# A change to a kernel

A Trainium2 kernel in raw Bass. Each change is traced through the code before it is run; then its result is given, and at the end why.

## The inputs

The reference program's inputs, by name, type and shape:

~~~text
L0_attn_hidden_states: float32 [2, 2048, 128]
L0_attn_Wq: float32 [128, 128]
L0_attn_bq: float32 [128]
L0_attn_Wk: float32 [128, 128]
L0_attn_bk: float32 [128]
L0_attn_Wv: float32 [128, 128]
L0_attn_bv: float32 [128]
L0_attn_Wo: float32 [128, 128]
L0_attn_bo: float32 [128]
L0_attn_Wtq: float32 [2, 128]
L0_attn_btq: float32 [2]
L0_attn_Wfq: float32 [128, 2]
L0_attn_bfq: float32 [128]
L0_ffn_router_w: float32 [16, 128]
L0_ffn_bias: float32 [16]
L0_ffn_gate_w: float32 [16, 128, 128]
L0_ffn_up_w: float32 [16, 128, 128]
L0_ffn_down_w: float32 [16, 128, 128]
L0_ffn_sh_gate_w: float32 [128, 256]
L0_ffn_sh_up_w: float32 [128, 256]
L0_ffn_sh_down_w: float32 [256, 128]
L0_c: float32 [2, 128]
L0_wmod: float32 [128, 768]
~~~

## The kernel

This version passes the check below. Parts that the changes do not touch are left out, as marked.

~~~python
from contextlib import ExitStack
import numpy as np
import concourse.bass as bass
from concourse import mybir
F32 = mybir.dt.float32
BF16 = mybir.dt.bfloat16
F16 = mybir.dt.float16
U32 = mybir.dt.uint32
ALU = mybir.AluOpType
ACT = mybir.ActivationFunctionType
X = mybir.AxisListType.X
P = 128
NB = 2
N = 2048
BLK = N // P
W = 512
CH = N // W
PER = W // P
E = 16
NS = 2
EX = E + NS
GRP = 4
EPG = E // GRP
TOP = 4
SCALE = 2.5
EPS = 1e-5
NEAR = 0.25
WEDGE = 2.4417243e-4
HUGE = float(2.0 ** 90)
HUGER = float(2.0 ** 110)
FEAT = 27
TINY = 1e-30
QK_UP = 16.0
H_UP = 32.0
W_UP = 64.0
G_UP = 32.0
ROWS = 3
PIECE = EX // 2
STEPS = EX * CH
HELD = 4
STATS = 0
NORM = STATS + CH
QUERIES = 9
POSITIONS = 10
FEATURES = 17
SPREAD = 19
VALUES = {21: (0,), 22: (1,), 23: (2,), 24: (3,)}
BASE = 18
PIECES = 25
CHUNKS_ROW = [i // PER + 1 for i in range(BLK)]
CHUNKS_BEFORE = [sum(CHUNKS_ROW[:i]) for i in range(BLK + 1)]
NCH = CHUNKS_BEFORE[BLK]
CHUNKS = [(i, c) for i in range(BLK) for c in range(CHUNKS_ROW[i])]
EXP_AT = {n + CHUNKS_ROW[i]: n for n, (i, c) in enumerate(CHUNKS)}
TURN_AT = {n + CHUNKS_ROW[i] + 1: n for n, (i, c) in enumerate(CHUNKS)}
RISE_AT = {CHUNKS_BEFORE[i - ROWS + 1] + CHUNKS_ROW[i - ROWS]: i for i in range(ROWS, BLK)}
MEASURES_AT = {0: [2]}
for slot, i in RISE_AT.items():
    for c in range(CHUNKS_ROW[i]):
        MEASURES_AT.setdefault(slot + c, []).append(CHUNKS_BEFORE[i] + c)
PRODUCT_AT = {slot + 1: n for slot, n in TURN_AT.items()}
FINISH_AT = {slot + 1: CHUNKS[n][0] for slot, n in PRODUCT_AT.items() if CHUNKS[n][1] == CHUNKS_ROW[CHUNKS[n][0]] - 1}
SLOTS = max(FINISH_AT) + 1
ROOT_AT = {slot: i // PER for slot, i in FINISH_AT.items() if i % PER == PER - 1}
NORM_AT = {slot + 2: g for slot, g in ROOT_AT.items() if g < CH - 1}
SHIFT_AT = {slot + 1: g for slot, g in NORM_AT.items()}
SPLIT_AT = {slot + 1: g for slot, g in SHIFT_AT.items()}
BASE_PARTS = 3
BASE_AT = {first + every * n: (g, n) for g, first, every in ((1, 0, 1), (2, 8, 2), (3, 20, 2)) for n in range(BASE_PARTS)}
THIRD = PIECE // 3
WEIGHTS_AT = {first + n: (1 + lot, n) for lot, first in enumerate((3, 13, 25)) for n in range(3)}
PROJECTIONS = (((0, 5), (4, 3), (5, 7), (1, 5), (6, 7), (2, 5), (7, 7), (3, 5)),
               tuple((m, m % 2) for m in range(2 * CH)))
LATE_PROJECTIONS = {0: (4, 5), 1: (6,), 2: (7,)}
LATE_VALUES = {0: 1, 1: 2, 2: 3}
EARLY = (0, (CH - 1) * PER)
LAST = ((CH - 1) * PER, BLK)
ROUTE_PARTS = 6
FINE = 2
POOL_FROM = CHUNKS_BEFORE[14]
LOGITS_AT = max(SPLIT_AT) + 1
ROUTE_AT = {SLOTS - 4 - ROUTE_PARTS + n: n for n in range(ROUTE_PARTS)}
COMB_AT = {SLOTS - CH + 1 + n: n for n in range(CH - 1)}
HELD_WEIGHTS = 3
DOWN_PIECE = PER
DOWN_PIECES = -(-EX // DOWN_PIECE)
DOWN_AT = CHUNKS_BEFORE[BLK] + 1
ADDS = E + 1
LATE_STEPS = 5 + ROUTE_PARTS
SPREAD_PARTS = {6 + 4 * n: n for n in range(FINE * ROUTE_PARTS)}
LATE_END = max(SPREAD_PARTS) + 1
class Chain:
    def __init__(self, engine, semaphore):
        self.engine, self.semaphore, self.n = engine, semaphore, 0
    def step(self, instruction):
        instruction.then_inc(self.semaphore, 1)
        self.n += 1
    def settle(self):
        self.engine.wait_ge(self.semaphore, self.n)
def build(nc, hs, Wq, bq, Wk, bk, Wv, bv, Wo, bo, Wtq, btq, Wfq, bfq, router_w, router_b,
          gate_w, up_w, down_w, sh_gate_w, sh_up_w, sh_down_w, cvec, wmod, out):
    ctx = ExitStack()
    shares = nc.dram_tensor("shares", (E, N), F32, kind="Internal").ap()
    with ctx:
        def sb(name, shape, dt=F32):
            return ctx.enter_context(nc.sbuf_tensor(name, shape, dt))
        def sem(name):
            return ctx.enter_context(nc.semaphore(name))
        bank = [ctx.enter_context(nc.psum_tensor(f"bank{i}", [P, W], F32)) for i in range(8)]
# ... lines 110 to 197 left out
        norm_ready = sem("norm_ready"); norm_turned = sem("norm_turned"); h_ready = sem("h_ready")
# ... lines 199 to 206 left out
        spread_ready = [sem(f"spread_ready{n}") for n in range(2)]
        dist_made = sem("dist_made"); dist_used = sem("dist_used")
        scores_made = sem("scores_made"); scores_masked = sem("scores_masked")
        rise_ready = sem("rise_ready")
        dx_ready = sem("dx_ready")
        measure_ready = sem("measure_ready")
        max_ready = sem("max_ready"); probs_ready = sem("probs_ready")
        probs_turned = sem("probs_turned"); turned_copied = sem("turned_copied")
        turned_used = sem("turned_used"); row_ready = sem("row_ready")
        logits_made = sem("logits_made"); sig_ready = sem("sig_ready")
        comb_ready = sem("comb_ready"); comb_turned = sem("comb_turned"); comb_copied = sem("comb_copied")
# ... lines 218 to 222 left out
        hidden_ready = sem("hidden_ready"); silu_weighted = sem("silu_weighted"); act_ready = sem("act_ready")
        y_copied = sem("y_copied"); y_turned = sem("y_turned")
        expert_added = sem("expert_added"); out_ready = sem("out_ready"); stored = sem("stored")
        block = ctx.enter_context(nc.Block())
        def batch_view(t):
            return t.rearrange("b (n p) d -> p (b n) d", p=P)
        def run(first, inputs, attention, step, late, finish=None):
            first()
            for n in range(SLOTS):
                if finish:
                    finish(0, n)
                attention(0, n)
            for s in range(NB * STEPS + 3):
                b, t = divmod(s, STEPS)
                if finish and b + 1 < NB and 0 <= t - PIECES < SLOTS:
                    finish(b + 1, t - PIECES)
                step(s)
                if b < NB and t < (LATE_STEPS if b + 1 < NB else LATE_END):
                    late(b, t)
                if b + 1 < NB:
                    n = t - PIECES
                    if n < 0:
                        inputs(b + 1, t)
                    if 0 <= n < SLOTS:
                        attention(b + 1, n)
        def ring(b, which, n):
            first, second = ((0, 3), (1, 4), (2, 5), (7, 6))[which]
            return bank[second if b == 0 and n % 2 else first]
        def by_pool(b, m):
            return b > 0 or m >= POOL_FROM
        def pooled(b, m):
            return b * NCH + m - POOL_FROM + 1
        def gate_bank(s):
            return bank[((3, 5) if smooth(s) else (3, 2))[s % 2]]
        def up_bank(s):
            return bank[4 if smooth(s) else (4, 5)[s % 2]]
        def adds_before(d):
            n = d - (NB - 1) * STEPS
            return ADDS * (n // EX) + min(n % EX, E)
        def down_bank(s):
            return bank[6 if smooth(s) else adds_before(s) % 2]
        def down_piece(q):
            lot = slice(q * DOWN_PIECE, min((q + 1) * DOWN_PIECE, EX))
            held = dx[:, q % 2, 0:(lot.stop - lot.start) * P].rearrange("p (e d) -> p e d", d=P)
            return lot, held
        def norm_bank(which, g):
            if which == 0:
                return bank[g % 2]
            return bank[7 if g == CH - 1 else 2]
        def value_bank(b, g):
            return bank[(6 if g else 4) if b == 0 else g % 2]
        def root(b, what, g=0):
            if b == 0:
                return {"norm": 1 + g, "unit": CH + 1, "deviation": CH + 2, "mix": CH + 3 + g}[what]
            return 2 * CH + 2 + {"norm": 1, "unit": 2, "deviation": 3, "mix": 4 + g}[what]
        def xn_block(which, g, k):
            return xn[:, (g if which == 0 else g % 2) * PER + k, :]
        def turned_features(n):
            return (frT, flT)[n // 2][:, (n % 2) * 8 * P:(n % 2 + 1) * 8 * P]
        FEAT_BANK = ((2, 0, 1, 6), (2, 0, 1, 2))
        def spread_bank(b, g):
            return bank[(2, 6)[g % 2] if b == 0 else 2]
        def behind(b):
            return 2 if b == 0 else 1
        def smooth(s):
            return s < (NB - 1) * STEPS
        def ends_chunk(s, lag):
            return s >= lag and (s - lag) % EX == EX - 1
        @block.sync
        def _(sp):
            for g in range(CH):
                lot = slice(g * PER, (g + 1) * PER)
                sp.dma_start(x[:, lot, :], batch_view(hs)[:, lot, :]).then_inc(x_loaded[g], 16)
            for dst, src in ((wo, Wo), (wv, Wv), (rw, router_w)):
                sp.dma_start(dst[:, :], src).then_inc(mats_loaded, 16)
            sp.dma_start(wfq[:, :], Wfq).then_inc(cols_loaded, 16)
            for n, src in enumerate((bq, bk, bv, bo, bfq)):
                sp.dma_start(cols[:, n:n + 1], src.rearrange("(d o) -> d o", o=1)).then_inc(cols_loaded, 16)
            for dst, src in ((btq_bc, btq), (rb_bc, router_b)):
                sp.dma_start(dst[:, :], src.rearrange("(o d) -> o d", o=1).broadcast_to([P, dst.shape[1]]))\
                  .then_inc(cols_loaded, 16)
            for n in range(4):
                routed, shared = ((gate_w.rearrange("e d f -> d e f"), sh_gate_w.rearrange("d (s f) -> d s f", s=NS)),
                                  (up_w.rearrange("e d f -> d e f"), sh_up_w.rearrange("d (s f) -> d s f", s=NS))
                                  )[n // 2]
                if n == 2:
                    sp.dma_start(x[:, BLK:, :], batch_view(hs)[:, BLK:NB * BLK, :]).then_inc(next_loaded, 16)
                    sp.dma_start(wd[:, 0:E, :], down_w.rearrange("e f d -> f e d")).then_inc(wd_loaded, 16)
                    sp.dma_start(wd[:, E:EX, :], sh_down_w.rearrange("(s f) d -> f s d", s=NS)).then_inc(wd_loaded, 16)
                if n >= 2:
                    sp.wait_ge(stage_used, n - 1)
                dst = stage[:, n % 2, :, :]
                if n % 2 == 0:
                    sp.dma_start(dst, routed[:, 0:PIECE, :]).then_inc(stage_loaded[0], 16)
                else:
                    sp.dma_start(dst[:, 0:E - PIECE, :], routed[:, PIECE:E, :]).then_inc(stage_loaded[1], 16)
                    sp.dma_start(dst[:, E - PIECE:PIECE, :], shared).then_inc(stage_loaded[1], 16)
            def store_shares(c):
                sp.wait_ge(comb_copied, c + 1)
                sp.dma_start(shares[:, c * W:(c + 1) * W], combT[:, c % 2, :]).then_inc(comb_stored[c], 16)
            def store_result(f):
                if f < (NB - 1) * CH:
                    sp.wait_ge(out_ready, f + 1)
                else:
                    sp.wait_ge(expert_added, ADDS * (f - (NB - 1) * CH + 1))
                sp.dma_start(batch_view(out)[:, f * PER:(f + 1) * PER, :],
                             x[:, f * PER:(f + 1) * PER, :]).then_inc(stored, 16)
# ... lines 330 to 348 left out
        def _(pool):
# ... lines 350 to 387 left out
            def power(dst, src, exponent, count):
                pool.wait_ge(root_asked, count)
                pool.tensor_tensor(dst, src, exponent, ALU.pow).then_inc(root_ready, 1)
            def norm_root(lot, count):
                pool.wait_ge(root_asked, count)
                chain.step(pool.tensor_tensor(rs[:, lot], ve[:, lot], minus_half[:, lot], ALU.pow)); chain.settle()
                pool.tensor_tensor(nmr[:, lot], mneg[:, lot], rs[:, lot], ALU.mult).then_inc(root_ready, 1)
            def split(n, third):
# ... lines 396 to 404 left out
                if third == 2:
                    chain.settle()
                    last.then_inc(stage_used, 1)
                else:
                    chain.step(last)
            def base(b, g, part_of):
# ... lines 411 to 416 left out
                def spread(n):
                    return terms[:, b, n:n + 1, :].broadcast_to([P, PER, P])
                if part_of == 0:
                    chain.step(pool.tensor_tensor(held, held, spread(3), ALU.mult)); chain.settle()
# ... lines 421 to 430 left out
            def measure(b, m):
                i, c = CHUNKS[m]
                w = min(W, (i + 1) * P - c * W)
                pool.wait_ge(dx_ready, pooled(b, m))
                o = row[:, i % ROWS, c * W:c * W + w]
                pool.tensor_tensor(o, o, dx[:, pooled(b, m) % 2, 0:w], ALU.subtract).then_inc(measure_ready, 1)
            def first():
                for g in range(CH):
                    norm_root(slice(g * PER, (g + 1) * PER), root(0, "norm", g))
                for third in range(3):
                    split(0, third)
                power(runit[:, :], nrm[:, :], minus_half[:, :], root(0, "unit"))
                power(sdv[:, :], var[:, :], half[:, :], root(0, "deviation"))
                pool.wait_ge(feat_ready, 1)
                for part_of in range(BASE_PARTS):
                    base(0, 0, part_of)
# ... lines 447 to 459 left out
            def attention(b, n):
                for m in MEASURES_AT.get(n, ()):
                    if by_pool(b, m):
                        measure(b, m)
                if n in ROOT_AT:
                    lot = slice(ROOT_AT[n] * PER, (ROOT_AT[n] + 1) * PER)
                    norm_root(lot, root(b, "mix", ROOT_AT[n]))
                if n in BASE_AT:
                    base(b, *BASE_AT[n])
                if b == 0 and n in WEIGHTS_AT:
                    split(*WEIGHTS_AT[n])
            def weigh(s):
                e = s % EX
                n = E * (s // EX) + e
                if e >= E:
                    return
                pool.wait_ge(hidden_ready, s + 1)
                pool.wait_ge(weight_loaded[n % HELD_WEIGHTS], 16 * (n // HELD_WEIGHTS + 1))
                if s >= 2:
                    pool.wait_ge(act_ready, s - 1)
                pool.tensor_tensor(sw[:, s % 2, :], hid[:, s % 2, :], wb[:, n % HELD_WEIGHTS, :], ALU.mult)\
                    .then_inc(silu_weighted, 1)
            def step(s):
                if s == 0:
                    weigh(0)
                if smooth(s + 1):
                    weigh(s + 1)
                n = s - (NB - 1) * STEPS
                if 0 <= n < STEPS:
                    pool.wait_ge(act_high, n + 1)
                    if n >= HELD:
                        pool.wait_ge(down_made, s - HELD + 1)
                    pool.tensor_tensor(gp[:, n % HELD, 1, :], act_g[:, s % 2, :], gp[:, n % HELD, 0, :], ALU.subtract)\
                        .then_inc(act_split, 1)
            def late(b, t):
                pass
            run(first, inputs, attention, step, late)
        @block.scalar
        def _(act):
# ... lines 499 to 503 left out
            act.activation(sc2[:, :], c2[:, :], ACT.Silu).then_inc(set_act, 1)
            def shift(b, which, g):
                act.wait_ge(norm_turned, 2 * CH * b + which * CH + g + 1)
                src = norm_bank(which, g)
                act.activation(hT[:, g * W:(g + 1) * W], src[:, :], ACT.Identity,
                               bias=md[:, 3 * which, b:b + 1], scale=md[:, 3 * which + 1, b:b + 1])\
                   .then_inc(h_ready, 1)
            def layer_norm(b, which, g):
                act.wait_ge(root_ready, root(b, ("norm", "mix")[which], g))
                if which or b:
                    act.wait_ge(norm_turned, 2 * CH * b + which * CH + g - 1)
                for k in range(PER):
                    i = g * PER + k
                    act.activation(xn_block(which, g, k), x[:, b * BLK + i, :], ACT.Identity,
                                   bias=nmr[:, i:i + 1], scale=rs[:, i:i + 1]).then_inc(norm_ready, 1)
            def rise(b, m):
# ... lines 520 to 522 left out
                if i >= ROWS:
                    act.wait_ge(probs_turned, NCH * b + CHUNKS_BEFORE[i - ROWS] + min(c + 1, CHUNKS_ROW[i - ROWS]))
                act.activation(row[:, i % ROWS, lot], yb[:, lot], ACT.Abs, bias=nyi[:, i:i + 1]).then_inc(rise_ready, 1)
                if by_pool(b, m):
                    if pooled(b, m) > 2:
                        act.wait_ge(measure_ready, pooled(b, m) - 2)
                    act.wait_ge(rise_ready, NCH * b + m + 1)
                    act.activation(dx[:, pooled(b, m) % 2, 0:w], xb[:, lot], ACT.Identity, bias=nxi[:, i:i + 1])\
                       .then_inc(dx_ready, 1)
            def mixture_input(b, g):
                shift(b, 1, g)
                act.wait_ge(h_ready, 2 * CH * b + CH + g + 1)
                if b:
                    act.wait_ge(up_made, STEPS * (b - 1) + EX * (g + 1))
                lot = slice(g * W, (g + 1) * W)
                act.mul(h2[:, 0, lot], hT[:, lot], H_UP).then_inc(mix_high, 1)
            def project_high(b, p):
                m, at = PROJECTIONS[b][p]
                act.wait_ge(q_made, 2 * CH * b + p + 1)
                act.activation((qT, kT)[m // CH][:, 0, m % CH * W:(m % CH + 1) * W], bank[at][:, :],
                               ACT.Identity, bias=colu[:, m // CH:m // CH + 1]).then_inc(high_ready, 1)
            def value(b, g):
                act.wait_ge(v_made, CH * b + g + 1)
                act.copy(v[:, g * PER:(g + 1) * PER, :], value_bank(b, g)[:, :]).then_inc(v_ready, 1)
            def copy_features(b, n):
                act.wait_ge(feat_turned, 4 * b + n + 1)
                act.copy(turned_features(n), bank[FEAT_BANK[b][n]][0:FEAT, :].bitcast(BF16))\
                   .then_inc(feat_copied[0], 1)
            def copy_spread(b, g):
                act.wait_ge(spread_made[1], CH * b + g + 1)
                act.copy(yb[:, g * W:(g + 1) * W], bank[g % 2][:, :]).then_inc(spread_ready[1], 1)
            def first_rises(b):
                for m in range(2):
                    act.wait_ge(spread_ready[m], CH * (b + 1))
                for m in range(2):
                    rise(b, m)
            def first():
                for g in range(CH):
                    layer_norm(0, 0, g)
# ... lines 562 to 599 left out
            def attention(b, n):
                if b == 0 and n in LATE_PROJECTIONS:
                    for p in LATE_PROJECTIONS[n]:
                        project_high(b, p)
                    value(b, LATE_VALUES[n])
                if n in TURN_AT:
                    m = TURN_AT[n]
                    i, g = CHUNKS[m]
                    w = min(W, (i + 1) * P - g * W)
                    act.wait_ge(probs_turned, NCH * b + m + 1)
                    if m >= 2:
                        act.wait_ge(turned_used, NCH * b + m - 1)
                    act.copy(ptr[:, m % 2, 0:w], ring(b, 2, m)[:, 0:w]).then_inc(turned_copied, 1)
                if n in EXP_AT:
                    m = EXP_AT[n]
                    i, c = CHUNKS[m]
                    lot = slice(c * W, min((c + 1) * W, (i + 1) * P))
                    act.wait_ge(max_ready, BLK * b + i + 1)
                    act.activation(row[:, i % ROWS, lot], row[:, i % ROWS, lot], ACT.Exp, bias=nmx[:, i:i + 1],
                                   accum_out=rsum[:, i, c:c + 1]).then_inc(probs_ready, 1)
                for m in MEASURES_AT.get(n, ()):
                    rise(b, m)
                if n in NORM_AT:
                    layer_norm(b, 1, NORM_AT[n])
                if n in SHIFT_AT:
                    mixture_input(b, SHIFT_AT[n])
                if n == LOGITS_AT:
                    sigmoid(b, EARLY, bank[2], 0)
                if 0 <= n - DOWN_AT < DOWN_PIECES and b + 1 == NB:
                    q = n - DOWN_AT
                    lot, held = down_piece(q)
                    act.wait_ge(probs_turned, NCH * b + CHUNKS_BEFORE[BLK - 1])
                    act.wait_ge(wd_scaled, q + 1)
                    act.copy(wd_high[:, lot, :], held).then_inc(wd_high_ready, 1)
            def sigmoid(b, lot, src, n):
                act.wait_ge(logits_made, 2 * b + n + 1)
                act.activation(sig[:, lot[0]:lot[1], :], src[:, 0:(lot[1] - lot[0]) * E], ACT.Tanh,
                               scale=0.5 / (H_UP * W_UP)).then_inc(sig_ready, 1)
            def late(b, t):
                if t == 0:
                    layer_norm(b, 1, CH - 1)
                if t == 1:
                    mixture_input(b, CH - 1)
                if t == 3:
                    sigmoid(b, LAST, bank[7], 1)
            def silu(s):
                act.wait_ge(gate_made, s + 1)
                if s >= 2:
                    if smooth(s - 2):
                        act.wait_ge(hidden_ready, s - 1)
                    else:
                        act.wait_ge(act_ready, s - 1)
                func, half_of = (ACT.Tanh, 0.5) if smooth(s) else (ACT.Silu, 1.0)
                act.activation(sg[:, s % 2, :], gate_bank(s)[:, :], func, scale=half_of / (H_UP * W_UP))\
                   .then_inc(silu_ready, 1)
# ... lines 655 to 677 left out
        def _(pe):
# ... lines 679 to 682 left out
            def modulation(js, dst):
                for n, j in enumerate(js):
                    last = mm(dst[:, NB * n:NB * (n + 1)], wm[:, j * P:(j + 1) * P], sc[:, :], start=True, stop=True)
                return last
            pe.wait_ge(mod_loaded, 32)
            pe.wait_ge(set_dve, 1)
            modulation((0, 1), bank[5]).then_inc(set_pe, 1)
            modulation((2, 3, 4, 5), bank[7])
            def pair(out_bank, weights, data, start=True, stop=True):
                mm(out_bank, weights[0], data[0], start=start, stop=False)
                mm(out_bank, weights[0], data[1], start=False, stop=False)
                return mm(out_bank, weights[1], data[0], start=False, stop=stop)
            def turn_norm(b, which, g):
                if which == 0 and g >= 2:
                    pe.wait_ge(h_ready, 2 * CH * b + g - 1)
                pe.wait_ge(norm_ready, 2 * BLK * b + which * BLK + (g + 1) * PER)
                dst = norm_bank(which, g)
                for k in range(PER):
                    last = pe.transpose(dst[:, k * P:(k + 1) * P], xn_block(which, g, k), ident[:, :])
                last.then_inc(norm_turned, 1)
            def token_positions(b, g):
                pe.wait_ge(h_ready, 2 * CH * b + g + 1)
                for i in range(g * PER, (g + 1) * PER):
                    last = mm(bank[2][:, 2 * i:2 * i + 2], hT[:, i * P:(i + 1) * P], tqT[:, :],
                              start=True, stop=True)
                if g == CH - 1:
                    last.then_inc(pos_ready, 1)
            def sum_parts(b, n):
                pe.wait_ge(part_ready, 2 * b + n + 1)
                src = (part, mpart)[n]
                mm(bank[2][:, 0:src.shape[1]], ones[:, :], src[:, :], start=True, stop=True).then_inc(part_summed, 1)
            def project(b, p):
                m, at = PROJECTIONS[b][p]
                before = [k for k in range(p) if PROJECTIONS[b][k][1] == at]
                if before:
                    pe.wait_ge(q_ready, 2 * CH * b + before[-1] + 1)
                mm(bank[at][:, :], wT[:, m // CH, :], hT[:, m % CH * W:(m % CH + 1) * W],
                   start=True, stop=True).then_inc(q_made, 1)
            def value(b, g):
                if g >= 2:
                    pe.wait_ge(v_ready, CH * b + g - (1 if b else 0))
                for j, i in enumerate(range(g * PER, (g + 1) * PER)):
                    last = mm(value_bank(b, g)[:, j * P:(j + 1) * P], hT[:, i * P:(i + 1) * P], vh[:, b, :],
                              start=True, stop=True)
                last.then_inc(v_made, 1)
            def turn_features(b, n):
                for j in range(8):
                    last = pe.transpose(bank[FEAT_BANK[b][n]][0:FEAT, :].bitcast(BF16)[:, j * P:(j + 1) * P],
                                        (fr, fl)[n // 2][:, (n % 2) * 8 + j, :], identb[:, :])
                last.then_inc(feat_turned, 1)
            def spread(b, g):
                lot = frT[:, g * W:(g + 1) * W]
                if g >= 2:
                    pe.wait_ge(spread_ready[1], CH * b + g - 1)
                mm(bank[g % 2][:, :], sely[:, :], lot, start=True, stop=True).then_inc(spread_made[1], 1)
                back = 2 if b == 0 else 1
                if g >= back:
                    pe.wait_ge(spread_ready[0], CH * b + g - back + 1)
                mm(spread_bank(b, g)[:, :], selx[:, :], lot, start=True, stop=True).then_inc(spread_made[0], 1)
            def spread_columns(n, at):
                mm(bank[at][:, :], ones[:, :], diag[:, n * PER:(n + 1) * PER, :].rearrange("p n d -> p (n d)"),
                   start=True, stop=True).then_inc(cols_made, 1)
            def turn_weights_in():
                pe.wait_ge(mats_loaded, 16 * 6)
                pe.transpose(bank[3][:, 0:2], wtq[:, :], ident[0:2, 0:2])
                for n, w in enumerate((wq, wk, wo)):
                    pe.transpose(bank[6][:, n * P:(n + 1) * P], w[:, :], ident[:, :])
                pe.transpose(bank[3][:, 2:2 + E], rw[:, :], ident[0:E, 0:E]).then_inc(set_pe, 1)
            def first():
                turn_norm(0, 0, 0)
                turn_weights_in()
# ... lines 754 to 793 left out
                if k == POSITIONS + 1:
                    sum_parts(b, 0)
                if k == POSITIONS + 3:
                    sum_parts(b, 1)
                if QUERIES <= k < QUERIES + 2 * CH:
                    project(b, k - QUERIES)
                if k in VALUES:
                    if VALUES[k][0] == 0:
                        pe.wait_ge(spread_ready[1], CH * (b + 1))
                    for g in VALUES[k]:
                        value(b, g)
                if k in (FEATURES, FEATURES + 1):
                    pe.wait_ge(feat_ready, b + 1)
                    for n in (2 * (k - FEATURES), 2 * (k - FEATURES) + 1):
                        if n == 1:
                            pe.wait_ge(q_ready, 2 * CH * b + 2 * CH - 1)
                        if n == 2:
                            pe.wait_ge(q_ready, 2 * CH * (b + 1))
                        if n == 3:
                            pe.wait_ge(feat_copied[0], 2 * b + 1)
                        turn_features(b, n)
                if k in (SPREAD, SPREAD + 1):
                    for m in range(2):
                        pe.wait_ge(feat_copied[m], 2 * (b + 1))
                    for g in (2 * (k - SPREAD), 2 * (k - SPREAD) + 1):
                        spread(b, g)
            def attention(b, n):
                lag = behind(b)
                if n == 0:
                    pe.wait_ge(spread_ready[0], CH * (b + 1))
                    pe.wait_ge(spread_ready[1], CH * (b + 1))
                    if b:
                        pe.wait_ge(v_ready, CH * (b + 1))
                if n == 1 and b == 0:
                    pe.wait_ge(v_ready, 1)
                if n < NCH and b == 0 and CHUNKS[n][1] == 0 and CHUNKS[n][0] % PER == 0:
                    pe.wait_ge(q_ready, 2 * (CHUNKS[n][0] // PER + 1))
                if n < NCH:
                    i, c = CHUNKS[n]
                    w = min(W, (i + 1) * P - c * W)
                    if n >= lag:
                        pe.wait_ge(dist_used, NCH * b + n - lag + 1)
                    d = ring(b, 1, n)
                    diag = c == CHUNKS_ROW[i] - 1
                    last = mm(d[:, 0:w], flT[:, i * P:(i + 1) * P], frT[:, c * W:c * W + w], start=True, stop=not diag)
                    if diag:
                        last = mm(d[:, w - P:w], minus[:, :], causal[:, :], start=False, stop=True)
                    last.then_inc(dist_made, 1)
                    if n >= lag:
                        pe.wait_ge(scores_masked, NCH * b + n - lag + 1)
                    pair(ring(b, 0, n)[:, 0:w], [qT[:, h, i * P:(i + 1) * P] for h in range(2)],
                         [kT[:, h, c * W:c * W + w] for h in range(2)]).then_inc(scores_made, 1)
                if b == 0 and n in LATE_PROJECTIONS:
                    for p in LATE_PROJECTIONS[n]:
                        project(b, p)
                    value(b, LATE_VALUES[n])
                if n in TURN_AT:
                    m = TURN_AT[n]
                    i, g = CHUNKS[m]
                    if b == 0 and m == 1:
                        pe.wait_ge(q_ready, 2 * CH)
                    pe.wait_ge(probs_ready, NCH * b + m + 1)
                    if m >= lag:
                        pe.wait_ge(turned_copied, NCH * b + m - lag + 1)
                    norms, combs = sum(at < n for at in SHIFT_AT), sum(at < n for at in COMB_AT)
                    if norms:
                        pe.wait_ge(h_ready, 2 * CH * b + CH + norms)
                    if n > LOGITS_AT:
                        pe.wait_ge(sig_ready, 2 * b + 1)
                    if combs and b == 0:
                        pe.wait_ge(comb_copied, combs)
                    for k in range(min(PER, i + 1 - g * PER)):
                        j = g * PER + k
                        last = pe.transpose(ring(b, 2, m)[:, k * P:(k + 1) * P],
                                            row[:, i % ROWS, j * P:(j + 1) * P], ident[:, :])
                    last.then_inc(probs_turned, 1)
                if n in PRODUCT_AT:
                    m = PRODUCT_AT[n]
                    i, g = CHUNKS[m]
                    pe.wait_ge(turned_copied, NCH * b + m + 1)
                    if i == 0 and b:
                        pe.wait_ge(comb_copied, CH)
                    if m == 1 and b == 0:
                        pe.wait_ge(v_ready, CH)
                    if g == 0 and i >= lag:
                        pe.wait_ge(row_ready, BLK * b + i - lag + 1)
                    for k in range(min(PER, i + 1 - g * PER)):
                        j = g * PER + k
                        last = mm(ring(b, 3, i)[:, 0:P], ptr[:, m % 2, k * P:(k + 1) * P], v[:, j, :],
                                  start=(j == 0), stop=(j == i))
                    last.then_inc(turned_used, 1)
                if n in SHIFT_AT or n == LOGITS_AT or (n in COMB_AT and b == 0):
                    turned = sum(at <= n for at in TURN_AT)
                    if b == 0 and n in SHIFT_AT and (turned - 1) % 2:
                        turned -= 1
                    pe.wait_ge(turned_copied, NCH * b + turned)
                if n in SHIFT_AT:
                    turn_norm(b, 1, SHIFT_AT[n])
                if n == LOGITS_AT:
                    logits(b, EARLY, bank[2])
                if n in COMB_AT and b == 0:
                    if COMB_AT[n] == 0:
                        pe.wait_ge(comb_ready, 1)
                    else:
                        pe.wait_ge(comb_copied, COMB_AT[n])
                    turn_weights(COMB_AT[n], bank[2])
            def logits(b, lot, dst):
                pe.wait_ge(mix_split, CH * b + lot[1] // PER)
                for i in range(*lot):
                    last = pair(dst[:, (i - lot[0]) * E:(i - lot[0] + 1) * E],
                                [h2[:, h, i * P:(i + 1) * P] for h in range(2)], [rT[:, h, :] for h in range(2)])
                last.then_inc(logits_made, 1)
            def turn_weights(c, dst):
                for k in range(PER):
                    last = pe.transpose(dst[0:E, k * P:(k + 1) * P], comb[:, c * PER + k, :], ident[:, :])
                last.then_inc(comb_turned, 1)
            def late(b, t):
                if t == 1:
                    pe.wait_ge(row_ready, BLK * (b + 1))
                    turn_norm(b, 1, CH - 1)
                if t == 3:
                    logits(b, LAST, bank[7])
                if t == LATE_STEPS - 1 and b == 0:
                    pe.wait_ge(comb_ready, 2)
                    turn_weights(CH - 1, bank[7])
            def step(s):
                b, e, c = s // STEPS, s % EX, s // EX % CH
                data = [h2[:, h, c * W:(c + 1) * W] for h in range(2)]
                if s == 0:
                    pe.wait_ge(scores_masked, NCH)
                    pe.wait_ge(turned_copied, NCH)
                    pe.wait_ge(row_ready, BLK)
                    pe.wait_ge(stage_used, 4)
                    pe.wait_ge(wd_loaded, 32)
                def gate(s):
                    e, c = s % EX, s // EX % CH
                    if e == 0 and c in (0, CH - 1):
                        pe.wait_ge(mix_split, CH * (s // STEPS) + (CH if c else CH - 1))
                    if s == (NB - 1) * STEPS + 1:
                        pe.wait_ge(turned_copied, NB * NCH)
                    elif s >= 2 and smooth(s - 2):
                        pe.wait_ge(hidden_ready, s - 1)
                    elif s >= 2:
                        pe.wait_ge(silu_ready, s - 1)
                    pair(gate_bank(s)[:, :], [wg[:, h, e, :] for h in range(2)],
                         [h2[:, h, c * W:(c + 1) * W] for h in range(2)]).then_inc(gate_made, 1)
# ... lines 940 to 943 left out
                def up():
                    if s and smooth(s - 1):
                        pe.wait_ge(act_ready, s)
                    elif s and smooth(s - 2):
                        pe.wait_ge(hidden_ready, s - 1)
                    elif s:
                        pe.wait_ge(act_ready, s - 1)
                    pair(up_bank(s)[:, :], [wu[:, h, e, :] for h in range(2)], data).then_inc(up_made, 1)
# ... lines 952 to 959 left out
                if s >= 2 and smooth(s - 2):
# ... lines 961 to 964 left out
                    mm(bank[6][:, :], wd[:, d % EX, :], act_g[:, d % 2, :], start=(d % EX == 0),
                       stop=(d % EX == EX - 1)).then_inc(down_made, 1)
                if not smooth(s - 3):
                    d = s - 3
                    n = d - (NB - 1) * STEPS
                    pe.wait_ge(act_split, n + 1)
                    if n == 0:
                        pe.wait_ge(wd_ready, DOWN_PIECES)
                        pe.wait_ge(scores_masked, NB * NCH)
                        pe.wait_ge(dist_used, NB * NCH)
                    if d % EX != E:
                        if adds_before(d) >= 2:
                            pe.wait_ge(expert_added, adds_before(d) - 1)
                        both = (d - 1, d) if d % EX > E else (d,)
                        for k in range(PER):
                            for at in both:
# ... lines 981 to 984 left out
                        last.then_inc(down_made, len(both))
                if s < NB * STEPS and not (ends_chunk(s, 3) and smooth(s - 3)):
                    up()
            run(first, inputs, attention, step, late)
        @block.vector
        def _(dve):
            chain = Chain(dve, dve_step)
            step, settle = chain.step, chain.settle
            def ask_root(lot, answered):
                settle()
                if answered:
                    dve.wait_ge(root_ready, answered)
                step(dve.tensor_scalar(mneg[:, lot], mv[:, lot, 0], -1.0, None, ALU.mult)); settle()
                dve.tensor_scalar(ve[:, lot], mv[:, lot, 1], EPS, None, ALU.add).then_inc(root_asked, 1)
# ... lines 999 to 1013 left out
            def modulation_columns():
                dve.wait_ge(set_pe, 1)
                step(dve.tensor_copy(sc[:, :], bank[7][:, 0:NB])); settle()
                dve.sem_inc(set_dve, 1)
            def norm_columns():
                dve.wait_ge(set_pe, 2)
                step(dve.tensor_copy(md[:, 0:2, :], bank[5][:, 0:2 * NB])); settle()
                step(dve.tensor_scalar(md[:, 1, :], md[:, 1, :], 1.0, None, ALU.add)); settle()
                dve.sem_inc(set_dve, 1)
# ... lines 1023 to 1068 left out
            def value_weights():
                dve.wait_ge(cols_spread, 3)
                for b in range(NB):
                    step(dve.tensor_tensor(vh[:, b, :], bank[4][:, 0:P], spread_cols[:, b, 4, :], ALU.mult))
                settle()
                dve.sem_inc(set_dve, 1)
            def stats(b, i):
                step(dve.bn_stats(st[:, i, :], x[:, b * BLK + i, :])); settle()
                step(dve.bn_aggr(mv[:, i, :], st[:, i, :]))
            def positions(b):
                dve.wait_ge(pos_ready, b + 1)
                step(dve.tensor_tensor(qp[:, :, :], bank[2][:, 0:2 * BLK].rearrange("p (i k) -> p i k", k=2),
                                       btq_bc[:, :].unsqueeze(1).broadcast_to([P, BLK, 2]), ALU.add))
                settle()
                dve.tensor_reduce(part[:, :], qp[:, :, :].rearrange("p i k -> p k i"), X, ALU.add)\
                   .then_inc(part_ready, 1)
                step(dve.tensor_tensor(sq[:, :, :], qp[:, :, :], qp[:, :, :], ALU.mult)); settle()
                step(dve.tensor_tensor(nrm[:, :], sq[:, :, 0], sq[:, :, 1], ALU.add)); settle()
                dve.tensor_scalar(nrm[:, :], nrm[:, :], 1e-24, None, ALU.max).then_inc(root_asked, 1)
# ... lines 1088 to 1114 left out
            def unit_positions(b):
                dve.wait_ge(root_ready, root(b, "unit"))
                if b:
                    dve.wait_ge(base_ready, CH * b)
                dve.tensor_tensor(unit[:, :, :], qp[:, :, :], runit[:, :].unsqueeze(2).broadcast_to([P, BLK, 2]),
                                  ALU.mult).then_inc(unit_ready, 1)
            def threshold(b):
                dve.wait_ge(root_ready, root(b, "deviation"))
                step(dve.tensor_scalar(sdv[:, :], sdv[:, :], 1.25, None, ALU.mult)); settle()
                step(dve.scalar_tensor_tensor(out=thr[:, :], in0=msum[:, 3:4], scalar=2.0 / N, in1=sdv[:, :],
                                              op0=ALU.mult, op1=ALU.add))
                settle()
                step(dve.tensor_scalar(quant[:, :, 4], quant[:, :, 3], thr[:, 0:1], None, ALU.add)); settle()
                step(dve.tensor_copy(parts[:, 0, :, :], quant[:, :, :])); settle()
                step(dve.tensor_tensor(rest[:, :, :], quant[:, :, :], parts[:, 0, :, :], ALU.subtract)); settle()
                step(dve.tensor_copy(parts[:, 1, :, :], rest[:, :, :])); settle()
                step(dve.tensor_tensor(rest[:, :, :], rest[:, :, :], parts[:, 1, :, :], ALU.subtract)); settle()
                step(dve.tensor_copy(parts[:, 2, :, :], rest[:, :, :])); settle()
            def features():
                def by_part(a):
                    return parts[:, :, :, a].rearrange("p s i -> p i s")
# ... lines 1136 to 1147 left out
            def project_low(b, p):
                m, at = PROJECTIONS[b][p]
                q, n, lot = (qT, kT)[m // CH], m // CH, slice(m % CH * W, (m % CH + 1) * W)
                dve.wait_ge(high_ready, 2 * CH * b + p + 1)
                dve.scalar_tensor_tensor(out=q[:, 1, lot], in0=bank[at][:, :], scalar=colu[:, n:n + 1],
                                         in1=q[:, 0, lot], op0=ALU.add, op1=ALU.subtract)\
                   .then_inc(q_ready, 1)
            def copy_features(b, n):
                dve.wait_ge(feat_turned, 4 * b + n + 1)
                dve.tensor_copy(turned_features(n), bank[FEAT_BANK[b][n]][0:FEAT, :].bitcast(BF16))\
                   .then_inc(feat_copied[1], 1)
            def copy_spread(b, g):
                dve.wait_ge(spread_made[0], CH * b + g + 1)
                dve.tensor_copy(xb[:, g * W:(g + 1) * W], spread_bank(b, g)[:, :])\
                   .then_inc(spread_ready[0], 1)
            def first():
                input_stats(0, 0)
                modulation_columns()
# ... lines 1166 to 1210 left out
            def split_input(b, g):
                lot = slice(g * W, (g + 1) * W)
                dve.wait_ge(mix_high, CH * b + g + 1)
                dve.scalar_tensor_tensor(out=h2[:, 1, lot], in0=hT[:, lot], scalar=H_UP, in1=h2[:, 0, lot],
                                         op0=ALU.mult, op1=ALU.subtract).then_inc(mix_split, 1)
            def finish(b, n):
                if n in FINISH_AT:
                    i = FINISH_AT[n]
                    dve.wait_ge(probs_ready, NCH * b + CHUNKS_BEFORE[i + 1])
                    step(dve.tensor_reduce(rinv[:, i:i + 1], rsum[:, i, 0:CHUNKS_ROW[i]], X, ALU.add)); settle()
                    step(dve.reciprocal(rinv[:, i:i + 1], rinv[:, i:i + 1])); settle()
                    dve.wait_ge(turned_used, NCH * b + CHUNKS_BEFORE[i + 1])
                    dve.wait_ge(base_ready, CH * b + i // PER + 1)
                    own = x[:, b * BLK + i, :]
                    dve.scalar_tensor_tensor(out=own, in0=ring(b, 3, i)[:, 0:P], scalar=rinv[:, i:i + 1],
                                             in1=own, op0=ALU.mult, op1=ALU.add).then_inc(row_ready, 1)
            def attention(b, n):
                if n < NCH:
                    i, c = CHUNKS[n]
                    L = (i + 1) * P
                    o = row[:, i % ROWS, :]
                    if by_pool(b, n):
                        dve.wait_ge(measure_ready, pooled(b, n))
                    else:
                        lot = slice(c * W, min((c + 1) * W, L))
                        dve.wait_ge(rise_ready, NCH * b + n + 1)
                        step(dve.scalar_tensor_tensor(out=o[:, lot], in0=xb[:, lot], scalar=nxi[:, i:i + 1],
                                                      in1=o[:, lot], op0=ALU.add, op1=ALU.subtract, reverse1=True))
                        settle()
                    w = min(W, L - c * W)
                    dve.wait_ge(dist_made, NCH * b + n + 1)
                    dve.scalar_tensor_tensor(out=pen[:, n % 2, 0:w], in0=ring(b, 1, n)[:, 0:w], scalar=0.0,
                                             in1=o[:, c * W:c * W + w], op0=ALU.min, op1=ALU.min)\
                       .then_inc(dist_used, 1)
                    dve.wait_ge(dist_used, NCH * b + n + 1)
                    dve.wait_ge(scores_made, NCH * b + n + 1)
                    dve.tensor_tensor_reduce(o[:, c * W:c * W + w], ring(b, 0, n)[:, 0:w], pen[:, n % 2, 0:w],
                                             float(P) ** -0.5 / QK_UP ** 2, -3.0e38, ALU.add, ALU.max,
                                             mx[:, i, c:c + 1]).then_inc(scores_masked, 1)
                    if c == CHUNKS_ROW[i] - 1:
                        dve.wait_ge(scores_masked, NCH * b + n + 1)
                        dve.tensor_reduce(nmx[:, i:i + 1], mx[:, i, 0:c + 1], X, ALU.max, negate=True)\
                           .then_inc(max_ready, 1)
                if n in FINISH_AT:
                    i = FINISH_AT[n]
                    dve.wait_ge(row_ready, BLK * b + i + 1)
                    stats(b, i)
                if b == 0:
                    for p in LATE_PROJECTIONS.get(n, ()):
                        project_low(b, p)
                if n in ROOT_AT:
                    ask_root(slice(ROOT_AT[n] * PER, (ROOT_AT[n] + 1) * PER), root(b, "deviation"))
                if n in SPLIT_AT:
                    split_input(b, SPLIT_AT[n])
                if n in ROUTE_AT:
                    for k in range(FINE):
                        routing(b, EARLY, FINE * ROUTE_AT[n] + k)
                if n in COMB_AT and b == 0:
                    copy_weights(COMB_AT[n], bank[2])
                if b + 1 == NB:
                    q = n - DOWN_AT
                    if 0 <= q < DOWN_PIECES:
                        lot, held = down_piece(q)
                        if q == 0:
                            dve.wait_ge(wd_loaded, 32)
                            dve.wait_ge(measure_ready, pooled(b, NCH - 1))
                        if q >= 2:
                            dve.wait_ge(wd_ready, q - 1)
                        gate = spread_cols[:, b, 5:6, :].broadcast_to([P, lot.stop - lot.start, P])
                        dve.scalar_tensor_tensor(out=held, in0=wd[:, lot, :], scalar=W_UP, in1=gate,
                                                 op0=ALU.mult, op1=ALU.mult).then_inc(wd_scaled, 1)
                    if 0 <= q - 1 < DOWN_PIECES:
                        lot, held = down_piece(q - 1)
                        dve.wait_ge(wd_high_ready, q)
                        dve.tensor_tensor(wd_low[:, lot, :], held, wd_high[:, lot, :], ALU.subtract)\
                           .then_inc(wd_ready, 1)
            def late(b, t):
                if t == 2:
                    split_input(b, CH - 1)
                if 4 <= t < LATE_STEPS - 1 and b + 1 < NB:
                    for n in range(FINE):
                        routing(b, LAST, FINE * (t - 4) + n)
                if t in SPREAD_PARTS and b + 1 == NB:
                    routing(b, LAST, SPREAD_PARTS[t])
                if t == LATE_STEPS - 1 and b == 0:
                    copy_weights(CH - 1, bank[7])
            def copy_weights(c, src):
                dve.wait_ge(comb_turned, c + 1)
                if c >= 2:
                    dve.wait_ge(comb_stored[c - 2], 16)
                dve.tensor_copy(combT[:, c % 2, :], src[0:E, :]).then_inc(comb_copied, 1)
            def routing(b, lot, part_of):
# ... lines 1303 to 1308 left out
                if part_of == 0:
                    dve.wait_ge(sig_ready, 2 * b + (1 if lot == EARLY else 2))
                    step(dve.tensor_scalar(sig_, sig_, 1.0, 0.5, ALU.add, ALU.mult)); settle()
                    step(dve.tensor_tensor(score_, sig_, rb_bc[:, :].unsqueeze(1).broadcast_to([P, count, E]), ALU.add))
# ... lines 1313 to 1374 left out
            def hidden(s):
                dve.wait_ge(silu_ready, s + 1)
                if s >= 2 and (s - 2) % EX < E:
                    dve.wait_ge(silu_weighted, E * ((s - 2) // EX) + (s - 2) % EX + 1)
                elif s >= 2:
                    dve.wait_ge(act_ready, s - 1)
                dve.scalar_tensor_tensor(out=hid[:, s % 2, :], in0=sg[:, s % 2, :], scalar=1.0, in1=gate_bank(s)[:, :],
                                         op0=ALU.add, op1=ALU.mult).then_inc(hidden_ready, 1)
            def output(f):
                dve.wait_ge(y_turned, f + 1)
                o = x[:, f * PER:(f + 1) * PER, :]
                dve.tensor_tensor(o, o, bank[6][:, :].rearrange("p (k d) -> p k d", d=P), ALU.add).then_inc(out_ready, 1)
# ... lines 1387 to 1438 left out
_INS = ["L0_attn_hidden_states", "L0_attn_Wq", "L0_attn_bq", "L0_attn_Wk", "L0_attn_bk", "L0_attn_Wv",
# ... lines 1440 to 1442 left out
def kernel(**inputs):
# ... lines 1444 to 1447 left out
    for name in _INS:
        a = np.ascontiguousarray(inputs[name])
        arrays[f"in_{name}"] = a
        args.append(nc.dram_tensor(f"in_{name}", a.shape, mybir.dt.from_np(a.dtype), kind="ExternalInput").ap())
    args.append(nc.dram_tensor("out_x", (NB, N, P), F32, kind="ExternalOutput").ap())
# ... lines 1453 to 1456 left out
~~~

## The check

Each version is built for the chip and then run in the instruction-level simulator with its race detector on. The run must end, and the outputs must be finite and agree with the reference within bounds. A version can fail by a data race, a semaphore race, a deadlock, NaN or inf, wrong values, a read of memory that it has not written, or a refusal by the build. The simulator fills memory that was never written with NaN and refuses most reads of bytes that still belong to an earlier tile.

## Change 1, to the kernel above

~~~diff
--- before.py
+++ after.py
@@ -73,6 +73,7 @@
                tuple((m, m % 2) for m in range(2 * CH)))
 LATE_PROJECTIONS = {0: (4, 5), 1: (6,), 2: (7,)}
 LATE_VALUES = {0: 1, 1: 2, 2: 3}
+SINGLE = (0,)
 EARLY = (0, (CH - 1) * PER)
 LAST = ((CH - 1) * PER, BLK)
 ROUTE_PARTS = 6
@@ -247,7 +248,7 @@
                         attention(b + 1, n)
         def ring(b, which, n):
             first, second = ((0, 3), (1, 4), (2, 5), (7, 6))[which]
-            return bank[second if b == 0 and n % 2 else first]
+            return bank[second if behind(b, which) == 2 and n % 2 else first]
         def by_pool(b, m):
             return b > 0 or m >= POOL_FROM
         def pooled(b, m):
@@ -282,8 +283,8 @@
         FEAT_BANK = ((2, 0, 1, 6), (2, 0, 1, 2))
         def spread_bank(b, g):
             return bank[(2, 6)[g % 2] if b == 0 else 2]
-        def behind(b):
-            return 2 if b == 0 else 1
+        def behind(b, which):
+            return 2 if b == 0 and which not in SINGLE else 1
         def smooth(s):
             return s < (NB - 1) * STEPS
         def ends_chunk(s, lag):
@@ -818,7 +819,6 @@
                     for g in (2 * (k - SPREAD), 2 * (k - SPREAD) + 1):
                         spread(b, g)
             def attention(b, n):
-                lag = behind(b)
                 if n == 0:
                     pe.wait_ge(spread_ready[0], CH * (b + 1))
                     pe.wait_ge(spread_ready[1], CH * (b + 1))
@@ -831,16 +831,16 @@
                 if n < NCH:
                     i, c = CHUNKS[n]
                     w = min(W, (i + 1) * P - c * W)
-                    if n >= lag:
-                        pe.wait_ge(dist_used, NCH * b + n - lag + 1)
+                    if n >= behind(b, 1):
+                        pe.wait_ge(dist_used, NCH * b + n - behind(b, 1) + 1)
                     d = ring(b, 1, n)
                     diag = c == CHUNKS_ROW[i] - 1
                     last = mm(d[:, 0:w], flT[:, i * P:(i + 1) * P], frT[:, c * W:c * W + w], start=True, stop=not diag)
                     if diag:
                         last = mm(d[:, w - P:w], minus[:, :], causal[:, :], start=False, stop=True)
                     last.then_inc(dist_made, 1)
-                    if n >= lag:
-                        pe.wait_ge(scores_masked, NCH * b + n - lag + 1)
+                    if n >= behind(b, 0):
+                        pe.wait_ge(scores_masked, NCH * b + n - behind(b, 0) + 1)
                     pair(ring(b, 0, n)[:, 0:w], [qT[:, h, i * P:(i + 1) * P] for h in range(2)],
                          [kT[:, h, c * W:c * W + w] for h in range(2)]).then_inc(scores_made, 1)
                 if b == 0 and n in LATE_PROJECTIONS:
@@ -853,8 +853,8 @@
                     if b == 0 and m == 1:
                         pe.wait_ge(q_ready, 2 * CH)
                     pe.wait_ge(probs_ready, NCH * b + m + 1)
-                    if m >= lag:
-                        pe.wait_ge(turned_copied, NCH * b + m - lag + 1)
+                    if m >= behind(b, 2):
+                        pe.wait_ge(turned_copied, NCH * b + m - behind(b, 2) + 1)
                     norms, combs = sum(at < n for at in SHIFT_AT), sum(at < n for at in COMB_AT)
                     if norms:
                         pe.wait_ge(h_ready, 2 * CH * b + CH + norms)
@@ -875,8 +875,8 @@
                         pe.wait_ge(comb_copied, CH)
                     if m == 1 and b == 0:
                         pe.wait_ge(v_ready, CH)
-                    if g == 0 and i >= lag:
-                        pe.wait_ge(row_ready, BLK * b + i - lag + 1)
+                    if g == 0 and i >= behind(b, 3):
+                        pe.wait_ge(row_ready, BLK * b + i - behind(b, 3) + 1)
                     for k in range(min(PER, i + 1 - g * PER)):
                         j = g * PER + k
                         last = mm(ring(b, 3, i)[:, 0:P], ptr[:, m % 2, k * P:(k + 1) * P], v[:, j, :],
~~~

### Trace

1. Hunks in order.
 - Module constant `SINGLE = (0,)`, naming ring 0 (scores).
 - `ring`: the second bank is taken when `behind(b, which) == 2 and n % 2`. For b = 0 ring 0 becomes bank 0 only and drops bank 3. Rings 1, 2, 3 keep pairs (1,4), (2,5), (7,6).
 - `behind(b, which)`: 1 for ring 0 in batch 0, 2 for rings 1 to 3 in batch 0, 1 in batch 1.
 - PE `attention`: `lag` is removed.
 - The `dist_used` and `scores_masked` waits now take `behind(b, 1)` and `behind(b, 0)`.
 - The `turned_copied` wait takes `behind(b, 2)`.
 - The `row_ready` wait takes `behind(b, 3)`.

2. Names and arity. `ring` calls `behind`, defined later in `build`; calls happen only inside the blocks, after both definitions. Printed uses all pass two arguments, and `spread` has its own `back`. Every use of `lag` in PE `attention` is replaced; `ends_chunk` has its own parameter. Instructions and operand shapes are unchanged.

3. Do both sides of the score ring agree on the bank? PE writes `ring(b, 0, n)[:, 0:w]`, and DVE reads `ring(b, 0, n)[:, 0:w]` in `tensor_tensor_reduce`. Both go through the same function: chunk 0, 1, 39 of batch 0 all give bank 0. The sides agree.

4. Can PE overwrite bank 0 while DVE still reads it? The Trainium skill's PSUM page says a TensorE write and a VectorE read of one bank and quadrant at once collide, so a wait by bank is needed.
 - Chunk 0: no wait on `scores_masked`.
 - Chunk 1: `n >= 1`, wait for 0 + 1 - 1 + 1 = 1, the increment on the reduce of chunk 0.
 - Chunk 20: wait for 20, the reduce of chunk 19. Chunk 39: wait for 39, the reduce of chunk 38.
 The increment rides on the reading instruction itself, so it stands for completion. Only DVE raises this semaphore, one per chunk. The overwrite is ordered.

5. Who held bank 0 before chunk 0? Feature turn n = 1 and spread g = 2 use it. Spread is read by ACT `copy_spread`, raising `spread_ready[1]`, and PE waits `spread_ready[1] >= CH` at n == 0. Closed for the last reader. Within the slots and `late`, `norm_bank(1, g)` is 2 or 7, late projections use 7 and 5, values use 6, logits and weights use 2 or 7. None is bank 0.

6. Chunk 39 used to be in bank 3 and now sits in bank 0. Who takes bank 0 next? `inputs(1, t)` with `norm_bank(0, g) = bank[g % 2]`. `run` calls `step(0)` before `inputs(1, 0)`, and PE `step(0)` has `pe.wait_ge(scores_masked, NCH)` with NCH = 4 + 8 + 12 + 16 = 40. That covers chunk 39. The body of `inputs` is partly left out, but every PE write there queues behind that wait. Closed by that line.

7. Bank 3 loses its score use. Its earlier reader is projection p = 1 (m = 4, bank 3), read by ACT high and DVE low. The first gate bank is `bank[3]`. PE waits `q_ready` 2 at chunk 0, which covers p = 0 and 1, so the readers are done well before any gate. No order depended on the lost scores.

8. Rings 1 to 3. For b = 0, `behind` gives 2, the same numbers as before: `dist_used` n - 1, `turned_copied` m - 1, `row_ready` i - 1. For b = 1 every ring gives 1, also as before. The second distances bank 4 is still protected by the lag 2. `pen` (n % 2) is written and read by DVE alone and keeps its waits.

9. Can the tighter wait make a cycle? PE slot n now stops, after its distance product, until mask n - 1. Mask n - 1 needs scores n - 1 (PE slot n - 1), distances n - 1, the rise or measure of chunk n - 1, and DVE slots up to n - 2 complete.
 Slot 1: mask 0 needs rise 0, made in ACT `first`, and scores 0, already issued. It does not need projection 6, which PE issues later in slot 1.
 Slot 2: mask 1 needs DVE slot 0 finished, that is `project_low` of p = 4, 5, whose products PE issued in slot 0 and whose ACT halves run in ACT slot 0.
 Slot 3: mask 2 needs rise 2 (ACT slot 0, `MEASURES_AT = {0: [2]}`) and `project_low` of p = 6 from slot 1. No cycle.

10. Do rises ever need a later PE slot? Row 3: RISE slot 1 + 1 = 2 for chunk 3; it waits `probs_turned` 1, turned by PE in slot 2, while PE slot 4 is the one waiting for mask 3. Row 4: slot 2 + 1 = 3 for chunk 4. Row 15: CHUNKS_BEFORE[13] + 4 = 32, chunk 36. So a rise's slot is below its chunk, and PE has passed that slot. The exponent in ACT slot CHUNKS_BEFORE[i+1] needs the mask one slot earlier, so ACT does not block either.

11. Other DVE waits ahead of a mask. `finish` for row 0: chunk 0 gives exp 1, turn 2, product 3, finish 4; it waits for `turned_used` from PE slot 3, and PE waits for mask 4 only in slot 5. For row 11: product 28, finish 29. `split_input` at 33 needs PE `turn_norm` at 32; routing at 37 needs logits at 34. All come from PE slots no later than the DVE slot that waits. Pool `norm_root` at slot 29 waits on DVE slot 29, and measures of chunks from 32 up start in slot 28 (row 14: CHUNKS_BEFORE[12] + 4 = 28), with those in later slots following a finished DVE slot 29. DVE slot 29's mask is not pooled. The chain ends.

12. Accumulation bits. Scores use `pair` with `start=True` on the first product, and no other group is open in bank 0. Scores chunk n begins after chunk n - 1 was consumed, so clearing the bits costs nothing. Values are unchanged.

13. Weighing. The riskiest new access is PE's write of chunk 1 and later odd chunks into bank 0, closed by the `scores_masked` wait with `behind(b, 0) = 1`; the hand-over to batch 1 is closed by `scores_masked` NCH. The cost is lost overlap, not correctness. The printed lines show no race or cycle; the forecast is a pass.

Verdict before the run: it passes the check (chance of passing: 94 in 100).

### Result

The version passed the check.

## Why change 1 passed

A near version failed with a data race:

~~~text
PsumBankConflict: PSUM bank conflict (core 0): PE WRITE(bank2) and the earlier Activation READ(bank2) both use PSUM bank 2, partitions 0-31, and nothing orders them: the earlier instruction is Activation instruction #80 and engine PE is only synchronized with Activation instructions through #79.
Prior Instruction I-1236 : ACT TensorCopy wait:S[turned_used]>=6 out=[dt.float32@ptr_set+512:[[1024, 128], [1, 256]]] in=[dt.float32@bank2_set:[[512, 128], [1, 256]]]  update:S[turned_copied]++1
[cut]
~~~

From that version to this one (the hunks that bear on the fault; 5 others are left out):

~~~diff
--- before.py
+++ after.py
@@ -74,4 +74,5 @@
 LATE_PROJECTIONS = {0: (4, 5), 1: (6,), 2: (7,)}
 LATE_VALUES = {0: 1, 1: 2, 2: 3}
+SINGLE = (0,)
 EARLY = (0, (CH - 1) * PER)
 LAST = ((CH - 1) * PER, BLK)
@@ -248,5 +249,5 @@
         def ring(b, which, n):
             first, second = ((0, 3), (1, 4), (2, 5), (7, 6))[which]
-            return bank[second if b == 0 and n % 2 and which != 2 else first]
+            return bank[second if behind(b, which) == 2 and n % 2 else first]
         def by_pool(b, m):
             return b > 0 or m >= POOL_FROM
@@ -283,6 +284,6 @@
         def spread_bank(b, g):
             return bank[(2, 6)[g % 2] if b == 0 else 2]
-        def behind(b):
-            return 2 if b == 0 else 1
+        def behind(b, which):
+            return 2 if b == 0 and which not in SINGLE else 1
         def smooth(s):
             return s < (NB - 1) * STEPS
~~~

The easiest place to break is code that assumes which bank a ring uses. PE's hand-over into bank 2 has such a line: `if b == 0 and n in SHIFT_AT and (turned - 1) % 2: turned -= 1`. It skips the newest copy when its chunk is odd, which is sound only while odd ring 2 chunks sit in bank 5.

The near version kept ring 2 in bank 2 through `and which != 2`. Its message names the ACT copy with `turned_used` >= 6, hence m = 7 (row 5, w = 256, ptr half 1). That chunk turns in slot 10, which is also the first SHIFT_AT slot. There `turned` is 8, 7 is odd, so PE waits for 7 copies, through m = 6, and not for the copy of m = 7, which is #80. The unnamed PE write is likely `turn_norm(0, 1, 0)`. That a PE write and an ACT read of one bank and quadrant must be ordered is in the message and the PSUM page.

Here `SINGLE = (0,)` leaves ring 2 on banks 2 and 5, so the skip stays true. Only scores become single. Their reuse of bank 0 is closed by the `scores_masked` wait with `behind(b, 0)` = 1, and the hand-over to batch 1 by `pe.wait_ge(scores_masked, NCH)`.

On a chip. No chip run of this version is shown, and a pass in the simulator leaves that open.

The trace in hindsight. Step 4 decided it, with steps 5 to 7 on the banks' other users; step 8 kept ring 2 on two banks. None of them tests the parity line that the near version broke on.

Step 11 is false in "start in slot 28 (row 14: CHUNKS_BEFORE[12] + 4 = 28)". `RISE_AT` adds `CHUNKS_ROW[i - ROWS]`, here CHUNKS_ROW[11] = 3, so 24 + 3 = 27 and row 14 takes slots 27 to 30. Pool's measures still come before `norm_root` in a slot, and DVE slot 29's mask is chunk 29, below 32, so the conclusion stands.

The pass settles the deadlock question of steps 9 to 11 in the simulator. Step 6 relied on the partly left-out `inputs`.

To carry over. When a PSUM ring goes from two banks to one, check not only its own lag but every other wait that uses chunk parity to skip a reader, such as the `(turned - 1) % 2` line before another writer of that bank.
